# A change to a kernel

A Trainium2 kernel in raw Bass. Each change is traced through the code before it is run; then its result is given, and at the end why.

## The inputs

From the reference program:

~~~python
kernel_name = 'mk_cond_seq_d1_seqx_r2_d9c5c8'
~~~

The reference program's inputs, by name, type and shape:

~~~text
x: float32 [2, 2048, 512]
cond_1024: float32 [2, 512]
L0_cond_Wc: float32 [512, 3072]
L0_cond_bc: float32 [3072]
L0_cond_Wq: float32 [512, 512]
L0_cond_bq: float32 [512]
L0_cond_Wk: float32 [512, 512]
L0_cond_bk: float32 [512]
L0_cond_Wv: float32 [512, 512]
L0_cond_bv: float32 [512]
L0_cond_Wo: float32 [512, 512]
L0_cond_bo: float32 [512]
L0_cond_W1: float32 [512, 2048]
L0_cond_b1: float32 [2048]
L0_cond_W2: float32 [2048, 512]
L0_cond_b2: float32 [512]
~~~

## The kernel

This version passes the check below. Parts that the changes do not touch are left out, as marked.

~~~python
import concourse.bass as bass
from concourse import mybir
from contextlib import ExitStack
F32 = mybir.dt.float32
F32R = mybir.dt.float32r
ALU = mybir.AluOpType
ACT = mybir.ActivationFunctionType
AX = mybir.AxisListType
P = 128
B, S, H = 2, 2048, 512
NH = 16
DH = H // NH
# ... lines 13 to 15 left out
HPG = P // DH
G = NH // HPG
TOK = 512
TT = TOK // P
NBLK = B * S // TOK
BPB = S // TOK
# ... lines 22 to 25 left out
N_IT = B * G * BPB
# ... lines 27 to 29 left out
N_TILES = N_IT * NKT
N_BLOCKS = N_TILES // 2
N_QUADS = N_TILES // 4
# ... lines 33 to 41 stand in the diff
SCALE_MSA, SHIFT_MSA, SCALE_MLP, SHIFT_MLP = 0, KT, 2 * KT, 3 * KT
G_MSA, GBO, G_MLP, GB2 = range(4)
# ... lines 44 to 48 left out
class Shared:
    def __init__(self, nc, ctx):
        def sb(name, shape):
            return ctx.enter_context(nc.sbuf_tensor(name, shape, F32))
        self.ident = sb("ident", [P, P])
        self.ones = sb("ones", [P, P])
# ... lines 55 to 65 stand in the diff
    def __init__(self, nc, ctx):
        def sb(name, shape, dt=F32):
            return ctx.enter_context(nc.sbuf_tensor(name, shape, dt))
        self.space = [Space(nc, ctx, f"late{n}") for n in range(7)]
        self.wo = sb("wo", [P, KT, H])
# ... lines 71 to 78 stand in the diff
        self.y_normed, self.last_normed, self.y_stored = sem("y_normed"), sem("last_normed"), sem("y_stored")
        self.y_taken, self.d_taken, self.small_ready = sem("y_taken"), sem("d_taken"), sem("small_ready")
        self.inv_stored, self.inv_in = sem("inv_stored"), sem("inv_in")
class Feed:
    def __init__(self, nc, ctx, sh, late):
        def sb(name, shape, dt=F32):
            return ctx.enter_context(nc.sbuf_tensor(name, shape, dt))
        def sem(name):
            return ctx.enter_context(nc.semaphore(name))
        self.wo_raw, self.wo_hi, self.wo_lo = sh.space[1].plain, sh.space[2].parts, late.space[0].parts
        self.first_y, self.first_y_hi, self.first_y_lo = late.space[1].plain, late.space[3].parts, sh.space[0].parts
        self.xb = [sh.space[1].plain, late.space[2].plain]
        self.first_gated = self.xn = late.wo
# ... lines 92 to 102 stand in the diff
        self.norm_step, self.stats_seen, self.stats_ready = sem("norm_step2"), sem("stats_seen2"), sem("stats_ready2")
# ... lines 104 to 120 left out
def project(nc, sh, late, x, c, Wc, bc, Wq, bq, Wk, bk, Wv, bv, b1, bo, b2):
    with ExitStack() as ctx:
        def sb(name, shape, dt=F32):
            return ctx.enter_context(nc.sbuf_tensor(name, shape, dt))
        def pb(name, shape):
            return ctx.enter_context(nc.psum_tensor(name, shape, F32))
        def sem(name):
            return ctx.enter_context(nc.semaphore(name))
        rows = sb("rows", [ROWS, P])
        c_silu = sb("c_silu", [P, KT, P // KT])
# ... lines 131 to 136 stand in the diff
        wc = [t.plain for t in late.space[0:2]]
        bc_wide = late.space[2].plain
        xb = [t.plain for t in late.space[3:5]]
# ... lines 140 to 154 left out
        g_bank = pb("g_bank", [P, H])
        m_bank = [c_bank, g_bank]
# ... lines 157 to 160 left out
# ... lines 161 to 167 stand in the diff
# ... lines 168 to 198 left out
        def _(sp):
# ... lines 200 to 246 left out
            for k in range(NBLK - 1):
# ... lines 248 to 254 left out
# ... lines 255 to 263 stand in the diff
# ... lines 264 to 295 left out
        def _(v):
            steps = [0]
            def after(ins):
                steps[0] += 1
                ins.then_inc(dve, 1)
                v.wait_ge(dve, steps[0])
# ... lines 302 to 348 left out
            def mod_columns(e, column):
                v.wait_ge(g_done, RESULTS[e] + 1)
                part = PARTS[e]
                for b in range(B):
                    last = v.tensor_tensor(sh.mod[:, b, column:column + KT], g_bank[:, :].rearrange("p (t b) -> p b t", t=H // 2)[:, b, 0:KT],
                                           sh.vecs[:, ROW_BC + part * KT:ROW_BC + (part + 1) * KT], ALU.add)
                last.then_inc(g_taken, 1)
            def gate(e, b):
# ... lines 357 to 364 stand in the diff
                elif e == 3:
# ... lines 366 to 553 left out
def maxima_at(i, s):
    return [(1 + g // N_MAX, g % N_MAX) for g in range(maxima_issued(i, s), maxima_issued(i, s + 1)) if 1 + g // N_MAX < N_IT]
def row_at(i, s):
# ... lines 557 to 565 stand in the diff
        uses = []
        for i in range(N_IT):
            for s in range(N_SC):
                uses += [("max", j, n) for j, n in maxima_at(i, s)]
                if row_at(i, s):
# ... lines 571 to 577 stand in the diff
        for at, use in enumerate(uses):
            reader = "scalar" if use[0] == "sum" else "vector"
            counts[reader] += 1
            self.bank[use], self.count[use] = at % self.BANKS, counts[reader]
# ... lines 582 to 588 stand in the diff
    with ExitStack() as ctx:
        def sb(name, shape, dt=F32):
            return ctx.enter_context(nc.sbuf_tensor(name, shape, dt))
        def pb(name, shape):
            return ctx.enter_context(nc.psum_tensor(name, shape, F32))
        def sem(name):
            return ctx.enter_context(nc.semaphore(name))
        keys = [t.parts for t in key_spaces(sh, late)] + [sb("keys7", [STACK + 1, HPG, TOK], F32R)]
# ... lines 597 to 608 stand in the diff
        ring = MaxRing()
        last_banks = [m_bank[n] for n in ring.last_banks()]
# ... lines 611 to 614 left out
# ... lines 615 to 633 stand in the diff
        def quad_done(c):
            return quad_folded[c % 2], 16 * (c // 2 + 1)
        block = ctx.enter_context(nc.Block())
        @block.sync
        def _(sp):
# ... lines 639 to 654 left out
            def iteration(i):
# ... lines 656 to 672 left out
                if qt == BPB - 1 and more_groups:
                    next_v(i, 2)
# ... lines 675 to 680 stand in the diff
            sp.dma_start(feed.xb[0][:, :, :], x[0, 0:TOK, :].rearrange("(t p) d -> p t d", p=P)).then_inc(feed.x_in[0], 16)
            sp.wait_ge(feed.y_split, G)
            sp.dma_start(feed.w1_first[:, :, :], W1[:, 0:MLP // 4].rearrange("(t p) n -> p t n", p=P)).then_inc(feed.w1_in[0], 16)
            sp.wait_ge(s_done, N_SC * (N_IT - 1) + N_SC // BPB)
            sp.dma_start(feed.w2_first[:, :, :], W2[0:MLP // 4, :].rearrange("(j p) n -> p j n", p=P)).then_inc(feed.w2_in[0], 16)
        @block.gpsimd
        def _(pool):
# ... lines 688 to 696 left out
# ... lines 697 to 704 stand in the diff
                pool.wait_ge(p_done, HPG * (4 * c + 1) + hs.stop)
# ... lines 706 to 720 stand in the diff
                pool.wait_ge(first_ready, 2 * c + 2)
                pool.wait_ge(second_ready, 2 * c + 2)
                accumulate(first_home(c)[:, :, :], second_home(c)[:, :, :]).then_inc(quad_folded[c % 2], 16)
            def fold_half(h):
                pool.wait_ge(*quad_done(2 * h))
# ... lines 726 to 733 stand in the diff
# ... lines 734 to 737 left out
            WO_LO_AT = (LAST_QUAD - 6, LAST_QUAD - 5, LAST_QUAD - 4, LAST_QUAD - 3)
# ... lines 739 to 748 stand in the diff
                    first_pair(c, PAIR[0])
                if c % 2 == 1 and 3 <= c <= LAST_QUAD + 1:
                    fold_half((c - 3) // 2)
                if 1 <= c <= LAST_QUAD:
# ... lines 753 to 760 stand in the diff
                if c == LAST_QUAD + 2:
# ... lines 762 to 792 stand in the diff
                    act.wait_ge(inv_in, 16 * i)
                act.dma_start(sh.inv_rows, inv_small[:, :]).then_inc(inv_stored, 16)
            def load_inv(i):
                act.wait_ge(inv_stored, 16 * (i + 1))
                if i:
                    act.wait_ge(y_normed, i)
                act.dma_start(inv[:, :], sh.inv_rows.rearrange("h (a n) -> h a n", a=1).broadcast_to([HPG, DH, TOK])).then_inc(inv_in, 16)
# ... lines 800 to 806 stand in the diff
            def bias_first_y(g):
                act.wait_ge(feed.y_in[g], 16)
                act.activation(feed.first_y_hi[:, g, :], feed.first_y[:, g, :], ACT.Identity, bias=sh.vecs[:, ROW_BV + g:ROW_BV + g + 1])
                act.activation(feed.first_y[:, g, :], feed.first_y[:, g, :], ACT.Identity, bias=sh.vecs[:, ROW_BV + g:ROW_BV + g + 1]).then_inc(feed.y_biased, 1)
            def modulate_first(t):
                act.wait_ge(feed.t_done, t + 1)
                act.wait_ge(feed.xm_split, t + 1)
                act.activation(feed.xm[:, t, :], last_banks[t % 2][:, :], ACT.Identity, scale=sh.mod[:, 0, SCALE_MLP + t:SCALE_MLP + t + 1],
                               bias=sh.mod[:, 0, SHIFT_MLP + t:SHIFT_MLP + t + 1]).then_inc(feed.t_taken, 1)
            SPARE = (3, 7, 9, 11)
            def slot_free(tile):
                c, r = tile // 4, tile % 4
                act.wait_ge(av_done, tile + 1)
                if r == 0:
                    act.wait_ge(*firsts(c))
                if r == 2:
                    act.wait_ge(second_ready, 2 * c + 2)
            for i in range(N_IT):
                for t in range(NKT):
# ... lines 826 to 847 stand in the diff
                        bias_first_y(SPARE.index(t))
                    if i == N_IT - 1 and t in (12, 14):
# ... lines 850 to 854 left out
        def _(v):
# ... lines 856 to 862 left out
            def as_row(i):
                v.wait_ge(m_done, ring.count["row", i])
                if i:
                    v.wait_ge(row_in[(i - 1) % 2], 16 * ((i - 1) // 2 + 1))
# ... lines 867 to 887 stand in the diff
                v.wait_ge(feed.x1_step, t + 1)
                v.bn_stats(feed.stats[:, t, :], feed.xb[0][:, t, :]).then_inc(feed.norm_step, 1)
# ... lines 890 to 906 left out
            def first_split(t):
# ... lines 908 to 910 left out
# ... lines 911 to 920 stand in the diff
                                    probs[:, (4 * c + 1) % RING, hs, :], ALU.add).then_inc(last_first_ready, 1)
            for i in range(N_IT - 1):
                for s in range(N_SC):
                    for j, n in maxima_at(i, s):
                        maximum(j, n)
                        if n == N_MAX - 1:
# ... lines 927 to 935 stand in the diff
# ... lines 936 to 939 left out
# ... lines 940 to 945 stand in the diff
            first_split(0)
            first_split(1)
# ... lines 948 to 954 stand in the diff
                after = ring.free_after[use]
                if after is not None:
                    pe.wait_ge({"vector": m_taken, "scalar": d_taken}[after[0]], after[1])
# ... lines 958 to 981 left out
            def times_v(tile):
# ... lines 983 to 987 left out
                pe.wait_ge(p_done, HPG * (tile + 1))
                for h in range(HPG):
                    last = pe.matmul(y_bank[h * DH:(h + 1) * DH, :], vs[:, t, h * DH:(h + 1) * DH], probs[:, tile % RING, h, :],
# ... lines 991 to 1015 stand in the diff
                t, r = divmod(n, 3 * G)
# ... lines 1017 to 1027 stand in the diff
                y, w = ((feed.first_y_hi, feed.wo_hi), (feed.first_y_hi, feed.wo_lo), (feed.first_y_lo, feed.wo_hi))[part]
                last = pe.matmul(last_banks[(0, 2, 3, 1)[t]][:, :], y[:, g, s], w[:, g, :], start=r == 0, stop=r == 3 * G - 1)
# ... lines 1030 to 1047 left out
            for i in range(N_IT):
                pe.wait_ge(row_in[i % 2], 16 * (i // 2 + 1))
                for t in range(NKT):
# ... lines 1051 to 1060 left out
                    if i == N_IT - 1 and t in (11, 13):
                        first_transposes(t - 11)
# ... lines 1063 to 1077 stand in the diff
            return ctx.enter_context(nc.sbuf_tensor(name, shape, dt))
        def pb(name, shape):
            return ctx.enter_context(nc.psum_tensor(name, shape, F32))
        def sem(name):
            return ctx.enter_context(nc.semaphore(name))
# ... lines 1083 to 1087 left out
        xb, xn, xm, xm_hi, xm_lo = feed.xb, feed.xn, feed.xm, feed.xm_hi, feed.xm_lo
        stats, mv, var_eps, rstd, neg_half = feed.stats, feed.mv, feed.var_eps, feed.rstd, feed.neg_half
# ... lines 1090 to 1095 stand in the diff
        wo_bank = [o_bank, t_bank]
        w1_in, w2_in, y_in, x_in = feed.w1_in, feed.w2_in, feed.y_in, feed.x_in
        stored = [sem(f"stored{q}") for q in range(2)]
        y_biased, y_split, x_biased, wo_done, wo_taken, x1_step = feed.y_biased, feed.y_split, feed.x_biased, feed.wo_done, feed.wo_taken, feed.x1_step
# ... lines 1100 to 1105 left out
        x_blocks = x.rearrange("b (n t p) d -> (b n) p t d", t=TT, p=P)
# ... lines 1107 to 1113 stand in the diff
                group, tok = k // BPB * G, k % BPB * TOK
                sp.wait_ge(late.y_stored, 16 * (BPB * (group + G - 1) + k % BPB + 1))
                for g in range(G):
                    sp.dma_start(yb[:, g, :], sh.y_cols[group + g, :, tok:tok + TOK]).then_inc(y_in[g], 16)
            def load_w1(c):
                sp.dma_start(w1_raw[c][:, :, :], W1[:, c * MLP // 4:(c + 1) * MLP // 4].rearrange("(t p) n -> p t n", p=P)).then_inc(w1_in[c], 16)
# ... lines 1120 to 1132 stand in the diff
                load_w1(c)
                load_w2(c)
            def body(k, i, q, load_next):
                if load_next:
# ... lines 1137 to 1142 stand in the diff
                    sp.wait_ge(late.last_normed, 1)
                    store_y(N_IT - 1)
# ... lines 1145 to 1158 left out
        def _(pool):
            for s, n in ((h_split, 2), (down_done, 2), (acc_taken, 4)):
# ... lines 1161 to 1167 stand in the diff
                pool.tensor_tensor(xb[q][:, t, :], xb[q][:, t, :], gate(b, GBO), ALU.add).then_inc(x_biased, 1)
            def root(k):
                pool.wait_ge(stats_ready, k + 1)
# ... lines 1171 to 1176 stand in the diff
                pool.wait_ge(w1_hi_ready, n + 1)
# ... lines 1178 to 1182 left out
            def body(k, i, q, b, has_next):
                for j in range(MT):
                    n = MT * k + j
                    if has_next or j < MT - 2:
# ... lines 1187 to 1196 stand in the diff
# ... lines 1197 to 1207 left out
        def _(v):
# ... lines 1209 to 1231 left out
            def normalise(k, q):
                v.wait_ge(rstd_ready, k + 1)
                for t in range(TT):
                    last = v.tensor_scalar(xn[:, t, :], xb[q][:, t, :], mv[:, t, 0:1], rstd[:, t:t + 1], ALU.subtract, ALU.mult)
                last.then_inc(xn_ready, 1)
# ... lines 1237 to 1248 left out
            def split_h(n, j):
# ... lines 1250 to 1252 left out
# ... lines 1253 to 1258 stand in the diff
# ... lines 1259 to 1270 left out
            def body(k, q, b, next_b, has_next):
# ... lines 1272 to 1298 left out
# ... lines 1299 to 1309 stand in the diff
# ... lines 1310 to 1415 left out
        sh = Shared(nc, ctx)
        late = Late(nc, ctx)
        project(nc, sh, late, x, cond, Wc, bc, Wq, bq, Wk, bk, Wv, bv, b1, bo, b2)
        feed = Feed(nc, ctx, sh, late)
# ... lines 1420 to 1436 left out
~~~

## The check

Each version is built for the chip and then run in the instruction-level simulator with its race detector on. The run must end, and the outputs must be finite and agree with the reference within bounds. A version can fail by a data race, a semaphore race, a deadlock, NaN or inf, wrong values, a read of memory that it has not written, or a refusal by the build. The simulator fills memory that was never written with NaN and refuses most reads of bytes that still belong to an earlier tile. The race detector takes semaphore waits and drains, with what follows from them, as order. Queue order serves between TensorE's matmuls and transposes, except in the row-tile case below; on another engine it does not order a compute instruction's write after an earlier compute instruction's read, whatever the distance. It also counts as data races, when nothing orders them, two engines on one PSUM bank and 32-partition quadrant, reads included; two matmuls from different row tiles of one tiling mode into one bank and quadrant; and two Pool instructions in which different Q7 cores both read or both write the same 16 partitions, the cores being counted from each operand's start partition. A wait on an engine's compute instruction covers its earlier compute instructions. Most reads of SBUF or PSUM bytes last written under another tensor's name are refused, padding included.

## Change 1, to the kernel above

~~~diff
--- before.py
+++ after.py
@@ -33,9 +33,8 @@
 QPI = NKT // 4
 LAST_QUAD = N_QUADS - QPI
 RING = 5
-HALF_QUADS = 2
-LAST_HALF = LAST_QUAD // HALF_QUADS
-HPI = QPI // HALF_QUADS
+LAST = N_IT - 1
+HALVES = 4
 EARLY_LEAD, LEAD, BEFORE = 12, 20, 3
 ROW_BC, ROW_BQ, ROW_BK, ROW_BV, ROW_B1, ROW_C = 0, 6 * KT, 7 * KT, 8 * KT, 9 * KT, 9 * KT + MT
 ROWS = ROW_C + B * KT
@@ -55,11 +54,11 @@
         self.vecs = sb("vecs", [P, ROWS])
         self.bq_scaled = sb("bq_scaled", [P, KT])
         self.mod = sb("mod", [P, B, 4 * KT])
-        self.gates = sb("gates", [P, B, 4, H])
         self.space = [Space(nc, ctx, f"space{n}") for n in range(3)]
         self.q_parts = nc.dram_tensor("q_parts", [B * G, P, 2, S], F32, kind="Internal").ap()
         self.k_parts = nc.dram_tensor("k_parts", [B * G, P, 2, S], F32, kind="Internal").ap()
         self.v_rows = nc.dram_tensor("v_rows", [B * S, H], F32, kind="Internal").ap()
+        self.gate_rows = nc.dram_tensor("gate_rows", [P, B * 4, H], F32, kind="Internal").ap()
         self.inv_rows = nc.dram_tensor("inv_rows", [HPG, TOK], F32, kind="Internal").ap()
         self.y_cols = nc.dram_tensor("y_cols", [B * G, P, S], F32, kind="Internal").ap()
 class Late:
@@ -71,8 +70,8 @@
         self.part_max = sb("part_max", [P, 2, HPG * TT, BPB])
         self.neg_max = sb("neg_max", [P, HPG * TT])
         self.neg_max_row = sb("neg_max_row", [HPG * TT, P], F32R)
-        self.y_buf, self.d_raw, self.inv = sb("y_buf", [P, 2, TOK]), sb("d_raw", [P, HPI, TOK]), sb("inv", [P, TOK])
-        self.d_small, self.d_total = sb("d_small", [P, HPI, HPG * TOK // P]), sb("d_total", [P, HPG * TOK // P])
+        self.y_buf, self.d_raw, self.inv = sb("y_buf", [P, 3, TOK]), sb("d_raw", [P, 2, TOK]), sb("inv", [P, TOK])
+        self.d_small = sb("d_small", [P, HPG * TOK // P])
         self.inv_small = sb("inv_small", [P, HPG * TOK // P])
         def sem(name):
             return ctx.enter_context(nc.semaphore(name))
@@ -92,11 +91,13 @@
         self.xm, self.xm_hi, self.xm_lo = late.space[6].plain, late.space[3].parts, sh.space[0].parts
         self.w1_first, self.w2_first = late.space[1].plain, late.space[4].plain
         self.w1_parts = late.space[5].parts
+        self.first_gates = sb("first_gates", [P, 2, H])
         self.stats, self.mv = sb("stats2", [P, TT, 6]), sb("mv2", [P, TT, 2])
         self.var_eps, self.rstd, self.neg_half = sb("var_eps2", [P, TT]), sb("rstd2", [P, TT]), sb("neg_half2", [P, TT])
         self.bank = [ctx.enter_context(nc.psum_tensor(f"shared_bank{n}", [P, TOK], F32)) for n in range(MaxRing.BANKS)]
         self.w1_in, self.w2_in = [sem(f"w1_in{c}") for c in range(4)], [sem(f"w2_in{c}") for c in range(4)]
         self.y_in, self.x_in = [sem(f"y_in{g}") for g in range(G)], [sem(f"x2_in{q}") for q in range(2)]
+        self.gates_in = sem("gates_in")
         self.wo_in, self.wo_hi_ready, self.wo_split, self.half_ready = sem("wo_in"), sem("wo_hi_ready"), sem("wo_split"), sem("half_ready")
         self.y_biased, self.y_split = sem("y_biased"), sem("y_split")
         self.x_biased, self.wo_done, self.wo_taken, self.x1_step = sem("x_biased"), sem("wo_done"), sem("wo_taken"), sem("x1_step")
@@ -131,6 +132,7 @@
         select = sb("select", [P, B])
         select_wide = sb("select_wide", [P, B, P])
         c_part = sb("c_part", [P, 2, H])
+        gates = sb("gates", [P, B * 4, H])
         w_raw = [t.plain[:, :, :] for t in sh.space]
         w_hi = sb("w_hi", [P, 3, KT, H], F32R)
         w_lo = sb("w_lo", [P, 3, KT, H], F32R)
@@ -161,7 +163,7 @@
         x_in = [sem(f"x_in{n}") for n in range(2)]
         const_ready, rows_t, vecs_ready = sem("const_ready"), sem("rows_t"), sem("vecs_ready")
         km_early, qm_early = [sem(f"km_early{c}") for c in range(BPB)], [sem(f"qm_early{u}") for u in range(2)]
-        next_in, ones_early = sem("next_in"), sem("ones_early")
+        next_in, ones_early, gates_stored = sem("next_in"), sem("ones_early"), sem("gates_stored")
         em_done, em_taken, early_neg = sem("em_done"), sem("em_taken"), sem("early_neg")
         silu_ready, select_ready = sem("silu_ready"), sem("select_ready")
         c_done, c_taken, g_done, g_taken = sem("c_done"), sem("c_taken"), sem("g_done"), sem("g_taken")
@@ -255,9 +257,11 @@
                 if k == NBLK - 2:
                     sp.wait_ge(g_taken, LAST_RESULT)
                     load_early(qm[1], sh.q_parts, Q_PARTS, 1, qm_early[1])
+                    sp.dma_start(sh.gate_rows, gates[:, :, :]).then_inc(gates_stored, 16)
             store(NBLK - 1, NBLK // 2 - 1, 1, False)
             sp.wait_ge(next_in, 16)
             sp.wait_ge(ones_early, BPB)
+            sp.wait_ge(gates_stored, 16)
             for s in qk_stored:
                 sp.wait_ge(s, 1 + 16 * NBLK * N_QK // 4)
             for s in v_stored:
@@ -357,8 +361,8 @@
                 wide, gate, bias = ((0, G_MSA, GBO), (1, G_MLP, GB2))[e - 4]
                 v.wait_ge(wide_in, 16 * 4)
                 v.wait_ge(g_done, RESULTS[e] + b + 1)
-                after(v.tensor_tensor(sh.gates[:, b, gate, :], g_bank[:, :], bc_wide[:, wide, :], ALU.add))
-                v.tensor_tensor(sh.gates[:, b, bias, :], sh.gates[:, b, gate, :], bc_wide[:, 2 + wide, :], ALU.mult).then_inc(g_taken, 1)
+                after(v.tensor_tensor(gates[:, 4 * b + gate, :], g_bank[:, :], bc_wide[:, wide, :], ALU.add))
+                v.tensor_tensor(gates[:, 4 * b + bias, :], gates[:, 4 * b + gate, :], bc_wide[:, 2 + wide, :], ALU.mult).then_inc(g_taken, 1)
             def result(e, b):
                 if e == 2:
                     mod_columns(e, SHIFT_MLP)
@@ -557,9 +561,9 @@
     return i + 1 < N_IT and maxima_issued(i, s) <= N_MAX * (i + 1) + BEFORE - 1 < maxima_issued(i, s + 1)
 def due_sums(b):
     if b >= N_BLOCKS - 3:
-        first = LAST_HALF + b - (N_BLOCKS - 3)
-        return (first - 1, first) if first == LAST_HALF else (first,)
-    return ((b - 9) // 4,) if b >= 9 and b % 4 == 1 else ()
+        first = LAST + b - (N_BLOCKS - 3)
+        return (first - 1, first) if first == LAST else (first,)
+    return ((b - 16) // 8,) if b >= 16 and b % 8 == 0 else ()
 class MaxRing:
     BANKS = 4
     def __init__(self):
@@ -571,7 +575,7 @@
                     uses.append(("row", i + 1))
                 b, within = divmod(N_SC * i + s, 2 * HPG)
                 if within == 2 * HPG - 1:
-                    uses += [("sum", u) for u in due_sums(b) if u <= LAST_HALF]
+                    uses += [("sum", u) for u in due_sums(b) if u <= LAST]
         self.bank, self.count, self.free_after = {}, {}, {}
         counts = {"vector": 0, "scalar": 0}
         after = []
@@ -582,7 +586,7 @@
             after.append((reader, counts[reader]))
             self.free_after[use] = after[at - self.BANKS] if at >= self.BANKS else None
     def last_banks(self):
-        held = [self.bank["sum", LAST_HALF + n] for n in (-2, -1, 0)]
+        held = [self.bank["sum", LAST + n] for n in (-2, -1, 0)]
         unused, = set(range(self.BANKS)) - set(held)
         return [unused, *held]
 def attend(nc, sh, late, feed, x, Wo, W1, W2):
@@ -597,12 +601,12 @@
         queries = [t.parts for t in query_spaces(sh, late)]
         vs = sb("vs", [P, NKT, P])
         probs = sb("probs", [P, RING, HPG, TOK])
-        half_sum = [sb(f"half_sum{n}", [P, HPG, TOK]) for n in range(3)]
+        half_sum = [sb(f"half_sum{n}", [P, HPG, TOK]) for n in range(HALVES)]
         first_sum = [sb(f"first_sum{n}", [P, HPG, TOK]) for n in range(2)]
         second_sum = [sb("second_sum0", [P, HPG, TOK]), late.wo]
         part_max, neg_max, neg_max_row = late.part_max, late.neg_max, late.neg_max_row
         y_buf, d_raw, inv = late.y_buf, late.d_raw, late.inv
-        d_small, d_total, inv_small = late.d_small, late.d_total, late.inv_small
+        d_small, inv_small = late.d_small, late.inv_small
         s_bank = [pb(f"s_bank{n}", [P, TOK]) for n in range(3)]
         y_bank = pb("y_bank", [P, TOK])
         m_bank = feed.bank
@@ -615,19 +619,18 @@
         ones_row = sem("ones_row")
         s_done, p_done, av_done, d_done = sem("s_done"), sem("p_done"), sem("av_done"), sem("d_done")
         first_ready, second_ready, last_first_ready = sem("first_ready"), sem("second_ready"), sem("last_first_ready")
-        quad_folded, half_folded = [sem(f"quad_folded{n}") for n in range(2)], sem("half_folded")
+        last_third_ready = sem("last_third_ready")
+        quad_folded, half_folded, whole_folded = [sem(f"quad_folded{n}") for n in range(2)], sem("half_folded"), sem("whole_folded")
         y_taken, d_taken, y_normed, small_ready = late.y_taken, late.d_taken, late.y_normed, late.small_ready
-        d_moved, d_summed = sem("d_moved"), sem("d_summed")
+        d_moved = sem("d_moved")
         inv_stored, inv_in, y_stored = late.inv_stored, late.inv_in, late.y_stored
         m_done, m_taken, neg_ready = sem("m_done"), sem("m_taken"), sem("neg_ready")
         PAIR = (slice(0, HPG // 2), slice(HPG // 2, HPG))
         def first_home(c):
             if c >= LAST_QUAD:
-                return (half_sum[2], first_sum[0], first_sum[1], half_sum[2])[c - LAST_QUAD]
-            return half_sum[c // 2 % 3] if c % 2 == 0 else first_sum[c // 2 % 2]
+                return (half_sum[3], half_sum[2], first_sum[0], second_sum[0])[c - LAST_QUAD]
+            return half_sum[c // 2 % HALVES] if c % 2 == 0 else first_sum[c // 2 % 2]
         def second_home(c):
-            if c >= LAST_QUAD:
-                return (second_sum[0], half_sum[0], second_sum[0], half_sum[1])[c - LAST_QUAD]
             return second_sum[c % 2]
         def firsts(c):
             return (first_ready, 2 * c + 2) if c < LAST_QUAD else (last_first_ready, 2 * (c - LAST_QUAD) + 2)
@@ -675,6 +678,7 @@
                     next_v(i, 3)
             for c in range(BPB):
                 load_v(0, c)
+            sp.dma_start(feed.first_gates[:, :, :], sh.gate_rows[:, 0:2, :]).then_inc(feed.gates_in, 16)
             for i in range(N_IT - 1):
                 iteration(i)
             sp.wait_ge(feed.wo_split, KT)
@@ -697,8 +701,12 @@
             pool.wait_ge(feed.half_ready, 1)
             def first_free(c):
                 h = c // 2
-                if c % 2 == 0 and h >= 3:
-                    pool.wait_ge(d_done, h - 2)
+                if c % 2 == 0 and h >= HALVES:
+                    old = h - HALVES
+                    if old % 2 == 0:
+                        pool.wait_ge(d_done, old // 2 + 1)
+                    else:
+                        pool.wait_ge(whole_folded, 16 * (old // 2 + 1))
                 if c % 2 == 1 and h >= 2:
                     pool.wait_ge(half_folded, 16 * (h - 1))
             def first_pair(c, hs):
@@ -706,15 +714,22 @@
                 pool.tensor_tensor(first_home(c)[:, hs, :], probs[:, 4 * c % RING, hs, :],
                                    probs[:, (4 * c + 1) % RING, hs, :], ALU.add).then_inc(first_ready, 1)
             def second_pair(c):
-                if c < LAST_QUAD + 1:
-                    if c >= 2:
-                        pool.wait_ge(*quad_done(c - 2))
-                else:
-                    pool.wait_ge(d_done, LAST_HALF + (-1, 1, 0)[c - LAST_QUAD - 1])
+                if c >= 2:
+                    pool.wait_ge(*quad_done(c - 2))
                 for hs in PAIR:
                     pool.wait_ge(p_done, HPG * (4 * c + 3) + hs.stop)
                     pool.tensor_tensor(second_home(c)[:, hs, :], probs[:, (4 * c + 2) % RING, hs, :],
                                        probs[:, (4 * c + 3) % RING, hs, :], ALU.add).then_inc(second_ready, 1)
+            def last_adds(c):
+                home, q = first_home(c), c - LAST_QUAD
+                for n, hs in enumerate(PAIR):
+                    pool.wait_ge(last_first_ready, 2 * q + n + 1)
+                    pool.wait_ge(p_done, HPG * (4 * c + 2) + hs.stop)
+                    pool.tensor_tensor(home[:, hs, :], home[:, hs, :], probs[:, (4 * c + 2) % RING, hs, :], ALU.add).then_inc(last_third_ready, 1)
+                for n, hs in enumerate(PAIR):
+                    pool.wait_ge(last_third_ready, 2 * q + n + 1)
+                    pool.wait_ge(p_done, HPG * (4 * c + 3) + hs.stop)
+                    pool.tensor_tensor(home[:, hs, :], home[:, hs, :], probs[:, (4 * c + 3) % RING, hs, :], ALU.add).then_inc(second_ready, 1)
             def accumulate(onto, what):
                 return pool.dma_start(onto.rearrange("p h n -> p (h n)"), what.rearrange("p h n -> p (h n)"), accum_op=ALU.add)
             def fold_quad(c):
@@ -726,8 +741,9 @@
                 pool.wait_ge(*quad_done(2 * h + 1))
                 accumulate(first_home(2 * h)[:, :, :], first_home(2 * h + 1)[:, :, :]).then_inc(half_folded, 16)
             def first_bias(t):
+                pool.wait_ge(feed.gates_in, 16)
                 pool.wait_ge(feed.x_in[0], 16)
-                pool.tensor_tensor(feed.xb[0][:, t, :], feed.xb[0][:, t, :], sh.gates[:, 0, GBO, :], ALU.add).then_inc(feed.x_biased, 1)
+                pool.tensor_tensor(feed.xb[0][:, t, :], feed.xb[0][:, t, :], feed.first_gates[:, GBO, :], ALU.add).then_inc(feed.x_biased, 1)
             def first_root():
                 pool.wait_ge(feed.stats_ready, 1)
                 pool.tensor_tensor(feed.rstd[:, :], feed.var_eps[:, :], feed.neg_half[:, :], ALU.pow).then_inc(feed.rstd_ready, 1)
@@ -739,10 +755,13 @@
             def wo_low(t):
                 pool.wait_ge(feed.wo_hi_ready, t + 1)
                 pool.tensor_tensor(feed.wo_lo[:, t, :], feed.wo_raw[:, t, :], feed.wo_hi[:, t, :].bitcast(F32), ALU.subtract).then_inc(feed.wo_split, 1)
+            def fold_whole(i):
+                pool.wait_ge(half_folded, 16 * (2 * i + 2))
+                accumulate(half_sum[2 * i % HALVES][:, :, :], half_sum[(2 * i + 1) % HALVES][:, :, :]).then_inc(whole_folded, 16)
             def normalise(i):
                 pool.wait_ge(y_taken, i + 1)
                 pool.wait_ge(inv_in, 16 * (i + 1))
-                pool.tensor_tensor(y_buf[:, i % 2, :], y_buf[:, i % 2, :], inv[:, :], ALU.mult).then_inc(y_normed, 1)
+                pool.tensor_tensor(y_buf[:, i % 3, :], y_buf[:, i % 3, :], inv[:, :], ALU.mult).then_inc(y_normed, 1)
             for c in range(N_QUADS):
                 if c < LAST_QUAD:
                     first_free(c)
@@ -753,8 +772,10 @@
                     fold_quad(c - 1)
                 if c < LAST_QUAD:
                     first_pair(c, PAIR[1])
-                if c % QPI == QPI - 2 and c // QPI >= 2:
-                    normalise(c // QPI - 2)
+                if c % QPI == QPI - 2 and 1 <= c // QPI < LAST:
+                    fold_whole(c // QPI - 1)
+                if c % QPI == QPI - 2 and c // QPI >= 3:
+                    normalise(c // QPI - 3)
                 if c == LAST_QUAD:
                     for t in range(TT):
                         first_bias(t)
@@ -762,31 +783,33 @@
                     first_root()
                     first_w1_lo(0)
                     first_w1_lo(1)
-                second_pair(c)
+                if c < LAST_QUAD:
+                    second_pair(c)
+                else:
+                    last_adds(c)
                 if c in WO_LO_AT:
                     wo_low(WO_LO_AT.index(c))
         @block.scalar
         def _(act):
             def take_y(i):
                 act.wait_ge(av_done, NKT * (i + 1))
-                if i >= 2:
-                    act.wait_ge(y_stored, 16 * (i - 1))
-                act.activation(y_buf[:, i % 2, :], y_bank[:, :], ACT.Copy).then_inc(y_taken, 1)
-            def take_sum(h):
-                act.wait_ge(d_done, h + 1)
-                if h >= HPI and h % HPI == 0:
-                    act.wait_ge(d_moved, 16 * h)
-                act.activation(d_raw[:, h % HPI, :], m_bank[ring.bank["sum", h]][:, :], ACT.Copy).then_inc(d_taken, 1)
+                if i >= 3:
+                    act.wait_ge(y_stored, 16 * (i - 2))
+                act.activation(y_buf[:, i % 3, :], y_bank[:, :], ACT.Copy).then_inc(y_taken, 1)
+            def take_sum(i):
+                act.wait_ge(d_done, i + 1)
+                if i:
+                    act.wait_ge(d_moved, 16 * i)
+                act.activation(d_raw[:, 0, :], m_bank[ring.bank["sum", i]][:, :], ACT.Copy).then_inc(d_taken, 1)
             def take_last_sums():
-                act.wait_ge(d_done, LAST_HALF + QPI)
-                act.wait_ge(d_moved, 16 * LAST_HALF)
-                act.activation(d_raw[:, 0, :], m_bank[ring.bank["sum", LAST_HALF]][:, :], ACT.Copy).then_inc(d_taken, 1)
+                act.wait_ge(d_done, LAST + QPI)
+                act.wait_ge(d_moved, 16 * LAST)
+                act.activation(d_raw[:, 0, :], m_bank[ring.bank["sum", LAST]][:, :], ACT.Copy).then_inc(d_taken, 1)
             def move_sums(i):
-                act.wait_ge(d_taken, HPI * (i + 1))
+                act.wait_ge(d_taken, i + 1)
                 if i:
                     act.wait_ge(small_ready, i)
-                for q in range(HPI):
-                    act.dma_start(d_small[:, q, :], d_raw[0:P:DH, q, :]).then_inc(d_moved, 16)
+                act.dma_start(d_small[:, :], d_raw[0:P:DH, 0, :]).then_inc(d_moved, 16)
             def store_inv(i):
                 act.wait_ge(small_ready, i + 1)
                 if i:
@@ -800,7 +823,7 @@
             def store_y(i):
                 group, tok = i // BPB, i % BPB * TOK
                 act.wait_ge(y_normed, i + 1)
-                act.dma_start(sh.y_cols[group, :, tok:tok + TOK], y_buf[:, i % 2, :]).then_inc(y_stored, 16)
+                act.dma_start(sh.y_cols[group, :, tok:tok + TOK], y_buf[:, i % 3, :]).then_inc(y_stored, 16)
             def wo_high(t):
                 act.wait_ge(feed.wo_in, 16)
                 act.activation(feed.wo_hi[:, t, :], feed.wo_raw[:, t, :], ACT.Copy).then_inc(feed.wo_hi_ready, 1)
@@ -826,22 +849,31 @@
                     tile = NKT * i + t
                     if t == 2 and i:
                         take_y(i - 1)
-                    if tile >= 20 and tile % 8 == 4 and (tile - 20) // 8 < LAST_HALF:
-                        take_sum((tile - 20) // 8)
+                    if t == 4 and i >= 2:
+                        take_sum(i - 2)
+                    if t == 12 and i == LAST:
+                        take_sum(LAST - 1)
                     for h in range(HPG):
                         act.wait_ge(s_done, HPG * tile + h + 1)
                         if h == 0 and tile >= RING:
                             slot_free(tile - RING)
                         act.activation(probs[:, tile % RING, h, :], s_bank[(HPG * tile + h) % 3][:, :], ACT.Exp).then_inc(p_done, 1)
-                    if i >= 2:
+                    if i >= 3:
                         if t == 1:
-                            store_inv(i - 2)
+                            store_inv(i - 3)
                         if t == 5:
-                            load_inv(i - 2)
+                            load_inv(i - 3)
                         if t == 13:
-                            store_y(i - 2)
-                    if i and t == 13:
-                        move_sums(i - 1)
+                            store_y(i - 3)
+                    if i >= 2 and t == 7:
+                        move_sums(i - 2)
+                    if i == LAST:
+                        if t == 11:
+                            store_inv(LAST - 2)
+                        if t == 13:
+                            move_sums(LAST - 1)
+                        if t == 15:
+                            load_inv(LAST - 2)
                     if i == N_IT - 3 and t in SPARE:
                         wo_high(SPARE.index(t))
                     if i == N_IT - 2 and t in SPARE:
@@ -867,21 +899,20 @@
                 v.tensor_copy(neg_max_row[:, :], m_bank[ring.bank["row", i]][0:HPG * TT, 0:P]).then_inc(m_taken, 1)
             INVERT_AT = 3
             def invert_small(i):
-                v.wait_ge(d_moved, 16 * HPI * (i + 1))
-                v.tensor_reduce(d_total[:, :], d_small[:, :, :].rearrange("p q a -> p a q"), AX.X, ALU.add).then_inc(d_summed, 1)
-                v.wait_ge(d_summed, i + 1)
+                v.wait_ge(d_moved, 16 * (i + 1))
                 if i:
                     v.wait_ge(inv_stored, 16 * i)
-                v.reciprocal(inv_small[:, :], d_total[:, :]).then_inc(small_ready, 1)
+                v.reciprocal(inv_small[:, :], d_small[:, :]).then_inc(small_ready, 1)
             def first_y_low(g):
                 v.wait_ge(s_done, N_SC * (N_IT - 1))
                 v.wait_ge(feed.y_biased, g + 1)
                 v.tensor_tensor(feed.first_y_lo[:, g, :], feed.first_y[:, g, :], feed.first_y_hi[:, g, :].bitcast(F32),
                                 ALU.subtract).then_inc(feed.y_split, 1)
             def first_residual(t):
+                v.wait_ge(feed.gates_in, 16)
                 v.wait_ge(*quad_done(LAST_QUAD - 1))
                 v.wait_ge(feed.wo_done, 1 + t + 1)
-                v.tensor_tensor(feed.first_gated[:, t, :], last_banks[(0, 2, 3, 1)[t]][:, :], sh.gates[:, 0, G_MSA, :], ALU.mult).then_inc(feed.wo_taken, 1)
+                v.tensor_tensor(feed.first_gated[:, t, :], last_banks[(0, 2, 3, 1)[t]][:, :], feed.first_gates[:, G_MSA, :], ALU.mult).then_inc(feed.wo_taken, 1)
                 v.wait_ge(feed.wo_taken, 1 + t + 1)
                 v.wait_ge(feed.x_biased, t + 1)
                 v.tensor_tensor(feed.xb[0][:, t, :], feed.xb[0][:, t, :], feed.first_gated[:, t, :], ALU.add).then_inc(feed.x1_step, 1)
@@ -911,10 +942,14 @@
                 v.tensor_tensor(feed.xm_lo[:, t, :], feed.xm[:, t, :], feed.xm_hi[:, t, :].bitcast(F32), ALU.subtract).then_inc(feed.xm_split, 1)
             def last_first(q):
                 c = LAST_QUAD + q
-                if q % 3 == 0:
-                    v.wait_ge(d_done, LAST_HALF - 2 + q)
+                if q == 0:
+                    v.wait_ge(whole_folded, 16 * (LAST - 1))
+                elif q == 1:
+                    v.wait_ge(d_done, LAST - 1)
+                elif q == 2:
+                    v.wait_ge(half_folded, 16 * (LAST_QUAD // 2 - 1))
                 else:
-                    v.wait_ge(half_folded, 16 * (LAST_HALF - 2 + q))
+                    v.wait_ge(*quad_done(LAST_QUAD - 2))
                 for hs in PAIR:
                     v.wait_ge(p_done, HPG * (4 * c + 1) + hs.stop)
                     v.tensor_tensor(first_home(c)[:, hs, :], probs[:, 4 * c % RING, hs, :],
@@ -927,9 +962,9 @@
                             negative(j)
                     if row_at(i, s):
                         as_row(i + 1)
-                    if s == INVERT_AT and i >= 2:
-                        invert_small(i - 2)
-            invert_small(N_IT - 3)
+                    if s == INVERT_AT and i >= 3:
+                        invert_small(i - 3)
+            invert_small(LAST - 3)
             for g in range(G):
                 first_y_low(g)
             last_first(0)
@@ -940,6 +975,7 @@
             first_residual(3)
             first_variance()
             first_normalise()
+            invert_small(LAST - 2)
             last_first(2)
             first_w1_hi(0)
             first_w1_hi(1)
@@ -948,7 +984,7 @@
             last_first(3)
             first_split(2)
             first_split(3)
-            invert_small(N_IT - 2)
+            invert_small(LAST - 1)
         @block.tensor
         def _(pe):
             def bank_free(use):
@@ -991,25 +1027,27 @@
                                      start=(t == 0), stop=(t == NKT - 1))
                 last.then_inc(av_done, 1)
             def add_up(u, h, part, start, stop):
-                bank = m_bank[ring.bank["sum", min(u, LAST_HALF)]]
+                bank = m_bank[ring.bank["sum", min(u, LAST)]]
                 return pe.matmul(bank[h * DH:(h + 1) * DH, :], sh.ones[:, 0:DH], part, start=start, stop=stop)
             def sums(u):
-                if u <= LAST_HALF:
+                if u <= LAST:
                     bank_free(("sum", u))
-                if u in (LAST_HALF - 1, LAST_HALF):
-                    pe.wait_ge(feed.wo_taken, 1 + 2 + u - (LAST_HALF - 1))
-                if u < LAST_HALF:
-                    pe.wait_ge(half_folded, 16 * (u + 1))
+                if u in (LAST - 1, LAST):
+                    pe.wait_ge(feed.wo_taken, 1 + 2 + u - (LAST - 1))
+                if u < LAST - 1:
+                    pe.wait_ge(whole_folded, 16 * (u + 1))
                     for h in range(HPG):
-                        last = add_up(u, h, first_home(2 * u)[:, h, :], True, True)
+                        last = add_up(u, h, half_sum[2 * u % HALVES][:, h, :], True, True)
+                elif u == LAST - 1:
+                    pe.wait_ge(half_folded, 16 * (2 * u + 2))
+                    for h in range(HPG):
+                        add_up(u, h, half_sum[2 * u % HALVES][:, h, :], True, False)
+                        last = add_up(u, h, half_sum[(2 * u + 1) % HALVES][:, h, :], False, True)
                 else:
-                    c = LAST_QUAD + u - LAST_HALF
-                    pe.wait_ge(*firsts(c))
-                    for h in range(HPG):
-                        add_up(u, h, first_home(c)[:, h, :], c == LAST_QUAD, False)
+                    c = LAST_QUAD + u - LAST
                     pe.wait_ge(second_ready, 2 * c + 2)
                     for h in range(HPG):
-                        last = add_up(u, h, second_home(c)[:, h, :], False, c == N_QUADS - 1)
+                        last = add_up(u, h, first_home(c)[:, h, :], c == LAST_QUAD, c == N_QUADS - 1)
                 last.then_inc(d_done, 1)
             OUT_FROM = 6
             def first_out(n):
@@ -1017,11 +1055,9 @@
                 g, part = divmod(r, 3)
                 if n == 0:
                     pe.wait_ge(feed.wo_split, KT)
-                    pe.wait_ge(d_taken, LAST_HALF - 2)
-                if r == 0 and t in (1, 2):
                     pe.wait_ge(m_taken, ring.count["row", N_IT - 1])
                 if r == 0 and t == 3:
-                    pe.wait_ge(d_taken, LAST_HALF - 1)
+                    pe.wait_ge(d_taken, LAST - 1)
                 if t == 0 and part == 0:
                     pe.wait_ge(feed.y_split, g + 1)
                 s = slice(t * P, (t + 1) * P)
@@ -1063,15 +1099,19 @@
                         first_transposes(t - 10)
                     if t % 2 == 1:
                         b = (NKT * i + t) // 2
+                        if b % 8 == 0:
+                            for u in due_sums(b):
+                                sums(u)
                         if b:
                             times_v(2 * b - 2)
                             times_v(2 * b - 1)
-                        for u in due_sums(b):
-                            sums(u)
+                        if b % 8:
+                            for u in due_sums(b):
+                                sums(u)
             first_up()
             times_v(N_TILES - 2)
             times_v(N_TILES - 1)
-            sums(LAST_HALF + QPI - 1)
+            sums(LAST + QPI - 1)
 def feed_forward(nc, sh, late, feed, x, W1, W2, out):
     with ExitStack() as ctx:
         def sb(name, shape, dt=F32):
@@ -1090,6 +1130,8 @@
         h = sb("h", [P, 2, TOK])
         h_hi, h_lo = sb("h_hi", [P, 2, TOK], F32R), sb("h_lo", [P, 2, TOK], F32R)
         gated = sb("gated", [P, TT, TOK])
+        gates = sb("gates2", [P, B * 4 - 2, H])
+        gates_in = sem("gates2_in")
         acc_bank = [pb(f"acc_bank{t}", [P, H]) for t in range(TT)]
         first_up, second_up, t_bank, o_bank = [feed.bank[n] for n in MaxRing().last_banks()]
         up_bank = [first_up, second_up]
@@ -1107,7 +1149,7 @@
         out_blocks = out.rearrange("b (n t p) d -> (b n) t p d", t=TT, p=P)
         block = ctx.enter_context(nc.Block())
         def gate(b, which):
-            return sh.gates[:, bass.ds(b, 1), which, :].rearrange("p a n -> p (a n)")
+            return feed.first_gates[:, which, :] if 4 * b + which < 2 else gates[:, 4 * b + which - 2, :]
         @block.sync
         def _(sp):
             def load_y(k):
@@ -1120,13 +1162,15 @@
             def load_w2(c):
                 sp.dma_start(w2_raw[c][:, :, :], W2[c * MLP // 4:(c + 1) * MLP // 4, :].rearrange("(j p) n -> p j n", p=P)).then_inc(w2_in[c], 16)
             def store_y(i):
-                sp.dma_start(sh.y_cols[i // BPB, :, i % BPB * TOK:(i % BPB + 1) * TOK], late.y_buf[:, i % 2, :]).then_inc(late.y_stored, 16)
+                sp.dma_start(sh.y_cols[i // BPB, :, i % BPB * TOK:(i % BPB + 1) * TOK], late.y_buf[:, i % 3, :]).then_inc(late.y_stored, 16)
             load_y(1)
             sp.dma_start(xb[1][:, :, :], x_blocks[1]).then_inc(x_in[1], 16)
             sp.wait_ge(late.small_ready, N_IT - 1)
             sp.dma_start(sh.inv_rows, late.inv_small[:, :]).then_inc(late.inv_stored, 16)
             load_w1(1)
             load_w2(1)
+            sp.dma_start(gates[:, :, :], sh.gate_rows[:, 2:4 * B, :]).then_inc(gates_in, 16)
+            sp.wait_ge(late.y_normed, N_IT - 2)
             sp.wait_ge(late.inv_stored, 16 * (N_IT - 1))
             sp.dma_start(late.inv[:, :], sh.inv_rows.rearrange("h (a n) -> h a n", a=1).broadcast_to([HPG, DH, TOK])).then_inc(late.inv_in, 16)
             for c in (2, 3):
@@ -1137,6 +1181,8 @@
                     sp.wait_ge(y_split, KT * (k + 2))
                     load_y(k + 2)
                 if k == 0:
+                    store_y(N_IT - 3)
+                    sp.wait_ge(late.y_stored, 16 * (N_IT - 2))
                     sp.wait_ge(late.y_normed, N_IT - 1)
                     store_y(N_IT - 2)
                     sp.wait_ge(late.y_stored, 16 * (N_IT - 1))
@@ -1161,7 +1207,7 @@
                 pool.sem_inc(s, n)
             def normalise_y(i):
                 pool.wait_ge(late.inv_in, 16 * (i + 1))
-                pool.tensor_tensor(late.y_buf[:, i % 2, :], late.y_buf[:, i % 2, :], late.inv[:, :], ALU.mult).then_inc(late.y_normed, 1)
+                pool.tensor_tensor(late.y_buf[:, i % 3, :], late.y_buf[:, i % 3, :], late.inv[:, :], ALU.mult).then_inc(late.y_normed, 1)
             def bias_x(i, q, b, t):
                 if t == 0:
                     pool.wait_ge(x_in[q], 16 * (i + 1))
@@ -1171,6 +1217,7 @@
                 pool.tensor_tensor(rstd[:, :], var_eps[:, :], neg_half[:, :], ALU.pow).then_inc(rstd_ready, 1)
             def bias_x1(k, q, b, t):
                 if t == 0:
+                    pool.wait_ge(gates_in, 16)
                     pool.wait_ge(xn_ready, k + 1)
                 pool.tensor_tensor(xb[q][:, t, :], xb[q][:, t, :], gate(b, GB2), ALU.add).then_inc(x1_biased, 1)
             def split_w1(n, j):
@@ -1187,10 +1234,12 @@
                         split_w1(n + 2, (j + 2) % MT)
                     if has_next or j < MT - 1:
                         split_w2(n + 1, (j + 1) % MT)
-                    if k == 0 and 1 <= j < 1 + TT:
-                        bias_x1(0, 0, 0, j - 1)
-                    if k == 0 and j == 1 + TT:
+                    if k == 0 and j == 0:
+                        normalise_y(N_IT - 3)
+                    if k == 0 and j == 4:
                         normalise_y(N_IT - 2)
+                    if k == 0 and 5 <= j < 5 + TT:
+                        bias_x1(0, 0, 0, j - 5)
                     if has_next:
                         if 2 <= j < 2 + TT:
                             bias_x(i, 1 - q, b, j - 2)
@@ -1253,6 +1302,7 @@
                 v.wait_ge(h_hi_step, n + 1)
                 v.tensor_tensor(h_lo[:, j % 2, :], h[:, j % 2, :], h_hi[:, j % 2, :].bitcast(F32), ALU.subtract).then_inc(h_split, 1)
             def result_gated(k, b):
+                v.wait_ge(gates_in, 16)
                 v.wait_ge(down_done, 2 + MT * (k + 1))
                 for t in range(TT):
                     v.tensor_tensor(gated[:, t, :], acc_bank[t][:, :], gate(b, G_MLP), ALU.mult).then_inc(acc_taken, 1)
@@ -1299,11 +1349,11 @@
                 result(k, q)
             QUARTER = TOK // 4
             def invert_last(n):
-                v.wait_ge(late.d_taken, LAST_HALF + 1)
+                v.wait_ge(late.d_taken, LAST + 1)
                 s = slice(n * QUARTER, (n + 1) * QUARTER)
                 v.reciprocal(late.d_raw[:, 1, s], late.d_raw[:, 0, s]).then_inc(inv_ready, 1)
             def normalise_last():
-                u = (N_IT - 1) % 2
+                u = (N_IT - 1) % 3
                 v.wait_ge(late.y_taken, N_IT)
                 v.wait_ge(inv_ready, 4)
                 v.tensor_tensor(late.y_buf[:, u, :], late.y_buf[:, u, :], late.d_raw[:, 1, :], ALU.mult).then_inc(late.last_normed, 1)
~~~

### Trace

Step 1. Hunks in order.
- Constants: LAST=31 and HALVES=4 replace the half constants.
- Shared: `sh.gates` goes and DRAM `gate_rows` comes.
- Late: `y_buf` has 3 slots, `d_raw` 2, `d_small` is [P,16], and `d_total` is gone.
- Feed: `first_gates`, `gates_in`.
- project: local `gates` [P,8,H], stored under `gates_stored`.
- `due_sums`, `MaxRing`, `last_banks`: one sum per iteration.
- attend: four `half_sum`, new homes, `whole_folded`, `last_third_ready`.
- Pool: new `first_free`, `second_pair`, `last_adds`, `fold_whole`; `normalise` runs three iterations late.
- Act: `take_sum`, `move_sums` and the inverse steps are rescheduled.
- Vector: `invert_small`, `last_first`.
- PE: `sums`, `first_out` waits, and `sums` ahead of `times_v` when `b % 8 == 0`.
- feed_forward: `gates2`, `gates2_in`, and an extra normalise and store.

Step 2. Sizes per partition. `sh.gates` was 2*4*512*4 = 16 KiB. attend now has +8 (fourth `half_sum`), +2 (`y_buf`), +4 (`first_gates`), -16: about -2 KiB. feed_forward has +12 +4 +2 -16 = +2 KiB. project has +16 +2 -16 = +2 KiB. The full totals cannot be formed from the printed lines.

Step 3. Gates. The index `4 * b + gate` with values 0..3 writes all eight rows. The store follows `sp.wait_ge(g_taken, LAST_RESULT)`, and `sp.wait_ge(gates_stored, 16)` ends project. `first_gates` loads rows 0:2, which are G_MSA and GBO of batch 0, and its readers wait for `gates_in`. In feed_forward, `4 * b + which - 2` fits the load of rows 2:8, and both reader kinds wait for 16. The data path is sound.

Step 4. Pool buffers. `half_sum[h % 4]`: half 4 (c=8) replaces half 0, which sums(0) reads, and waits for d_done 1. Half 5 (c=10) replaces half 1, which fold_whole(0) reads, and waits for whole_folded 16. Half 61 (c=122) waits for old=57: 16*29. fold_whole(i) runs at c=4i+6, after fold_half(2i+1) at c=4i+5, and waits for 16*(2i+2). fold_whole(29) runs at c=122. Successive increments of `whole_folded` are kept apart: c=4j+2 waits for 16*(j-1) before it issues fold j-1.

Step 5. Last homes. Quad 124 takes half_sum[3] (half 59, read by fold_whole(29)) and waits for 16*30. Quad 125 takes half_sum[2] (half 58, holding whole 29) and waits for d_done 30. Quad 126 takes first_sum[0], last used by quad 121 of half 60, and waits for 16*61. Quad 127 takes second_sum[0] and waits for quad_done(122). All four match. `last_adds` waits on `last_first_ready` and `last_third_ready` before each in-place add.

Step 6. Sum schedule. `due_sums(16)=(0,)`, `due_sums(24)=(1,)`, `due_sums(248)=(29,)`, 253 gives (30,31), 254 gives 32, 255 gives 33, and sums(34) follows the loop. Block b=8I is reached at t=1 of iteration I, so sums(0) is issued on PE at I=2, t=1, which is s=7. MaxRing places it at s=7 as well, so the order agrees. The three banks of sums 29..31 are consecutive, and the fourth belonged to row 31, which `first_out` covers through `m_taken`.

Step 7. Does sums(0) itself get its data? It waits for whole_folded 16, issued at c=6 (tiles 24..27), while PE stands at tile 33. Pool at c=8 waits in `first_free` for d_done 1. Exp of tile 33 needs only slot 28, firsts(7), which comes before c=8. No cycle lies there.

Step 8. Who releases the bank of sum 0? `take_sum(i - 2)` on Act runs at `t == 4`, before the exp of tile 4 of the iteration but after all exps of tiles t=2 and t=3. Those exps wait for `s_done` up to s=15. The removed code had a sum at the end of t=3 (b=9, tile 19) and its take at tile 20, so nothing but exps already scored stood before it. Now the sum is at s=7 and the take sits behind eight further scores, s=8..15.

Step 9. Can PE issue s=8..15 without `d_taken` 1? `bank_free` makes the fourth ring use after sum 0 wait for `d_taken >= 1`, since BANKS=4. `part_max` holds HPG*TT*BPB = 64 partial maxima per iteration, each from one 512-column bank, and an iteration has 64 scores if N_SC is NKT*HPG, so about one maximum falls on each score step. The defining lines of N_MAX and `maxima_issued` are left out; the average follows from `part_max`, the even spread does not. With an even spread, the uses after sum 0 come at s=8, 9, 10 and 11, and the one near s=11 needs sum 0's bank.

Step 10. Follow it. PE stops near s=11 in `bank_free`, waiting for d_taken 1. Act has handled the exps up to about s=10 or 11 and waits in `act.wait_ge(s_done, HPG * tile + h + 1)` for a later score of t=2 or t=3. `take_sum(0)` stands behind those exps. PE cannot run its scores ahead to escape this: the later scores stand behind the `bank_free` wait in PE's queue. Vector has nothing that raises `d_taken`. PE and Act then wait on each other. Escape needs fewer than four maxima in s=8..14, about half of the average rate.

Step 11. The late case for comparison: sum 30 is at b=253, t=11, and `take_sum(LAST - 1)` is at t=12, directly after. In iteration 31 no maxima remain, so sum 29's late take at t=4 does no harm there. `first_out` for t=3 waits for d_taken 30, given by that take.

Step 12. y path. `take_y(3)` needs y_stored 16, from store_y(0) at i=3, t=13, ahead of take_y(3) at i=4, t=2. In the tail, SP stores y 29 after y_normed 30, then 30, then 31, each with its own wait. `d_raw[:, 0]` is reused under d_moved 16*i, and the move at t=7 precedes the next take. These agree.

Step 13. Weighing. Data, slot and bank bookkeeping checks out. What remains is the distance between sums at t=1 and its take at t=4, across about eight ring uses on four banks. If the maxima run at their average rate, the stop is certain at iteration 2 on every schedule. The forecast is a deadlock, with doubt only because the spread of the maxima is not printed.

Verdict before the run: it deadlocks (chance of passing: 33 in 100).

### Result

The version deadlocked.

~~~text
DeadlockException: Deadlock detected!
simulate(): machine quiescent with 23 timeline(s) still parked — deadlock:
  core 0 I-11497: parked on SemWait { wait: SyncWait { sync_type: semaphore, id: 236, ant_name: Some("m_done"), wait_mode: sem_ge_imm, wait_value: Some(150), wait_reg: None }, receive_overhead_ns: 7 }
  core 0 I-16251: parked on SemWait { wait: SyncWait { sync_type: semaphore, id: 104, ant_name: Some("d_taken"), wait_mode: sem_ge_imm, wait_value: Some(1), wait_reg: None }, receive_overhead_ns: 29 }
[cut]
~~~

## Trying a fix

Step 10 found the stop: "d_taken" at 1 is the bank wait for sum 0, which `take_sum(0)` alone ends, behind exps that need more scores; "m_done" at 150 is likely a vector use behind it. The take must follow block 8I. Separately, the SP store to `inv_rows` lacks order after `load_inv(29)`.

~~~diff
--- before.py
+++ after.py
@@ -850,5 +850,5 @@
                     if t == 2 and i:
                         take_y(i - 1)
-                    if t == 4 and i >= 2:
+                    if t == 2 and i >= 2:
                         take_sum(i - 2)
                     if t == 12 and i == LAST:
@@ -1167,4 +1167,5 @@
             sp.dma_start(xb[1][:, :, :], x_blocks[1]).then_inc(x_in[1], 16)
             sp.wait_ge(late.small_ready, N_IT - 1)
+            sp.wait_ge(late.inv_in, 16 * (N_IT - 2))
             sp.dma_start(sh.inv_rows, late.inv_small[:, :]).then_inc(late.inv_stored, 16)
             load_w1(1)
~~~

At `t == 2` the take needs only scores through s=7, the sum and the `times_v` calls of the same block, all issued before the next score, so the bank is released without later exps. The added wait, 16*30, counts loads 0 to 29, all issued in attend, so it cannot close a cycle. Space is unchanged. The risk is another fault that the early stop hid, in the last iteration or in the left-out lines; the printed counts agree. Chance of passing: 66 in 100.

The patched version passed the check.

The run confirms that the first stop is gone and that no other fault shows in the check; the patched version was not run on a chip. The move to `t == 2` cures the stop and keeps the new sum schedule, with the take still after `take_y`. The `inv_in` wait was not tested alone, so neither its need nor the race it guards against is proven; with left-out lines around it, that race is only likely. It holds the SP store, and the loads behind it, until load 29 has landed.

## Why change 1 failed

The deciding rule comes from the code: the engines' queues are in order, and `bank_free` holds the fourth ring use after a sum until its bank is copied out. The kernel before the change placed the first sum at the end of `t` = 3 and took it at tile 20, the next tile.

The second rule is for the DRAM scratch: a DMA that rewrites `inv_rows` must be ordered after the DMA that reads it. Before the change, Pool waited for that `inv_in` inside attend, at quad 126.

A chip would hang too (not run): semaphore waits and engine queues block there alike, and the Trainium skill's page on debugging hangs names an unsatisfiable set of waits as a cause.

The trace in hindsight. The forecast was right, for the right cause. Steps 8 to 10 decided it. Step 9 assumed an even spread of the maxima, whose defining lines are left out; the `d_taken` wait at 1 settles that at least four ring uses fall in that window.

Step 13's "Data, slot and bank bookkeeping checks out" goes too far: SP rewrites `inv_rows` after `small_ready` 31, and no printed wait there covers the read by `load_inv(LAST - 2)`. This likely is a data race (not run alone). The patched version adds that wait, `inv_in` 16*30. Step 12 missed it, having traced only y stores and `d_raw`.

To carry over. When a reduction into a shared bank ring, or the copy that frees its bank, is rescheduled, count the ring uses and the other engine's queued work between the write and the copy that frees the bank; also recheck every DRAM scratch rewrite when its readers are delayed.
